# A change to a kernel

A Trainium2 kernel in raw Bass. Each change is traced through the code before it is run; then its result is given, and at the end why.

## The inputs

From the reference program:

~~~python
kernel_name = 'mk_xattn_ffn_d1_seqx_r4_336b1c'
~~~

The reference program's inputs, by name, type and shape:

~~~text
x: float32 [8, 256, 256]
ctx_1024: float32 [8, 256, 256]
L0_xattn_W_q: float32 [256, 256]
L0_xattn_W_k: float32 [256, 256]
L0_xattn_W_v: float32 [256, 256]
L0_xattn_b_v: float32 [256]
L0_xattn_W_o: float32 [256, 256]
L0_xattn_b_o: float32 [256]
L0_ffn_wg: float32 [256, 8]
L0_ffn_w1: float32 [8, 256, 1024]
L0_ffn_b1: float32 [8, 1024]
L0_ffn_w2: float32 [8, 1024, 256]
L0_ffn_b2: float32 [8, 256]
~~~

## The kernel

This version passes the check below. Parts that the changes do not touch are left out, as marked.

~~~python
import struct
from contextlib import ExitStack
import concourse.bass as bass
from concourse import mybir
P = 128
F32 = mybir.dt.float32
F32R = mybir.dt.float32r
BF16 = mybir.dt.bfloat16
I32 = mybir.dt.int32
U32 = mybir.dt.uint32
ALU = mybir.AluOpType
ACT = mybir.ActivationFunctionType
AX_X = mybir.AxisListType.X
HEADS = 16
HD = 16
HPG = 4
# ... lines 17 to 24 left out
EXPERTS = 8
TOPK = 2
BUFS = 3
# ... lines 28 to 35 left out
def attention(nc, sem, sb, persist, x, ctx_in, Wq, Wk, Wv, bv, Wo, bo, wg, w1, b1, w2, b2, xn_rows, out):
    B, S, D = x.shape
    x_all, ident, dl_all, expert_all, ps = (persist[k] for k in ("x_all", "ident", "dl_all", "expert_all", "ps"))
    raw1, raw2, b1_sb, b2_bc = (persist[k] for k in ("raw1", "raw2", "b1_sb", "b2_bc"))
    tri, onesb, in_slot, eq = (persist[k] for k in ("tri", "onesb", "in_slot", "eq"))
    iota_e, iota_s, iota_g, iota_k, iota_p = (persist[k] for k in ("iota_e", "iota_s", "iota_g", "iota_k", "iota_p"))
    started = persist["started"]
    weights_loaded, biases_loaded = persist["weights_loaded"], persist["biases_loaded"]
# ... lines 44 to 46 left out
    bank = [ps[:, 2, :], ps[:, 6, :]]
    first_bank = [ps[:, 3, :], ps[:, 4, :], ps[:, 5, :]]
    w_raw = sb("w_raw", [P, 4, 2, D], F32)
    w_hi = sb("w_hi", [P, 4, 2, D], F32R)
    w_lo = sb("w_lo", [P, 4, 2, D], F32R)
# ... lines 52 to 64 left out
    st2 = sb("st2", [P, 2, 6], F32)
    mv2 = sb("mv2", [P, 2, 2], F32)
    ve2 = sb("ve2", [P, 2, 2], F32)
    rs2 = sb("rs2", [P, 2, 2], F32)
    xT_hi = sb("xT_hi", [P, 2, S], F32R)
    xT_lo = sb("xT_lo", [P, 2, S], F32R)
    cT_hi = sb("cT_hi", [P, 2, S], F32R)
    cT_lo = sb("cT_lo", [P, 2, S], F32R)
    q_part = {c: sb(f"q_{c}", [P, 2, S], BF16) for c in "hml"}
# ... lines 74 to 81 stand in the diff
    nmT = sb("nmT", [2 * HEADS, S], BF16)
    PT = [sb(f"PT{g}", [P, HPG * (S + P)], F32) for g in range(2)]
    OT = sb("OT", [P, GROUPS, S], F32)
    rec = sb("rec", [P, 2, HEADS], F32)
    attn = sb("attn", [P, 2, HEADS, HD], F32)
    aT_hi = sb("aT_hi", [P, 2, S], F32R)
    aT_lo = sb("aT_lo", [P, 2, S], F32R)
    x2n = sb("x2n", [P, 2, D], F32)
    x2T = sb("x2T", [P, 2, S], F32)
    TILES = 2 * B
    EARLY = TILES - 2
    SLOTS = TOPK * TILES
# ... lines 94 to 96 left out
    base = sb("base", [P, EXPERTS, TOPK, EARLY], F32)
# ... lines 98 to 108 left out
    const_tmp, const_ready, ones_ready, v_padded = sem("const_tmp"), sem("const_ready"), sem("ones_ready"), sem("v_padded")
    w_hi_ready, w_lo_ready = sem("w_hi_ready"), sem("w_lo_ready")
    ln1_stats, ln1_pow, xn_ready, xbo_ready = sem("ln1_stats"), sem("ln1_pow"), sem("xn_ready"), sem("xbo_ready")
# ... lines 112 to 119 left out
    q_zeroed = [sem(f"q_zeroed{b}") for b in range(BUFS)]
    k_filled = [sem(f"k_filled{b}") for b in range(BUFS)]
    a_done, max_done, nm_ready, nmT_done, nmT_ready = (sem(n) for n in ("a_done", "max_done", "nm_ready", "nmT_done", "nmT_ready"))
    b_done, exp_done, mask_done, av_done, ot_ready = (sem(n) for n in ("b_done", "exp_done", "mask_done", "av_done", "ot_ready"))
    ott_done, rec_ready, norm_done = sem("ott_done"), sem("rec_ready"), sem("norm_done")
# ... lines 125 to 131 stand in the diff
    in_tile = [free[:, n * TOPK * EARLY * SLOTS:(n + 1) * TOPK * EARLY * SLOTS].rearrange("p (k t g) -> p k t g", k=TOPK, g=SLOTS) for n in range(2)]
    early_count = ps[:, 0, 0:EXPERTS * TOPK * EARLY].rearrange("p (n t) -> p n t", t=EARLY)
    late_count = ps[:, 0, EXPERTS * TOPK * EARLY:EXPERTS * TOPK * TILES].rearrange("p (n t) -> p n t", t=2)
# ... lines 135 to 141 stand in the diff
    def proj_part(s):
        return s + 2 < B
    def max_part(s):
        return -1 <= s < B - 1
    def score_part(s):
        return 0 <= s < B
# ... lines 148 to 164 left out
    with block:
        @block.sync
        def _(sp):
# ... lines 168 to 192 left out
            def stack_keys(s, to):
# ... lines 194 to 198 left out
                sp.wait_ge(k_l_ready, s + 3)
                stack(Ks[to], K_PARTS, "l", k_part["l"], k_stacked)
            def step(s):
                to = (s + 2) % BUFS
                if s + 4 < B:
                    sp.wait_ge(cT_lo_ready, s + 3)
                    load_context(s + 4)
                if proj_part(s):
                    if s + 2 >= BUFS:
                        sp.wait_ge(b_done, GROUPS * s)
                    for row in (stack_keys, stack_queries) if s < 0 else (stack_queries, stack_keys):
                        row(s, to)
                if out_part(s):
                    sp.wait_ge(x2n_ready, 2 * s)
                    sp.dma_start(xn_tiles[s - 1], x2n[:, :, :]).then_inc(x2n_stored, 16)
                    sp.dma_start(out_tiles[s - 1], x_all[:, bass.ds(2 * (s - 1), 2), :]).then_inc(x2_stored, 16)
# ... lines 215 to 221 stand in the diff
        def _(pool):
            pool.memset(ident[:, :], 1.0).then_inc(const_tmp, 1)
            pool.wait_ge(const_tmp, 1)
            pool.affine_select(ident[:, :], ident[:, :], [[-1, P]], ALU.is_equal, 0.0, base=0, channel_multiplier=1).then_inc(const_ready, 1)
# ... lines 226 to 229 left out
            def fill_keys(b):
                pool.memset(Ks[b][:, :, :].rearrange("p h t -> p (h t)").bitcast(F32), ONES).then_inc(k_filled[b], 1)
            def zero_queries(b):
                pool.memset(Qs[b][:, :, :].rearrange("p h t -> p (h t)").bitcast(F32), 0.0).then_inc(q_zeroed[b], 1)
            def split_rest(rest, part, rest_ready, m_ready, l_ready, stacked, n):
# ... lines 235 to 239 left out
                pool.tensor_tensor(part["l"][:, :, :].rearrange("p a b -> p (a b)"), rest[:, :, :].rearrange("p a b -> p (a b)"),
                                   part["m"][:, :, :].rearrange("p a b -> p (a b)"), ALU.subtract).then_inc(l_ready, 1)
            def mask_constants():
                pool.memset(identb[:, :], 1.0).then_inc(const_tmp, 1)
                pool.memset(mask0[:, :, :], 0.0).then_inc(const_tmp, 1)
                pool.memset(mask1[:, :, :], 0.0).then_inc(const_tmp, 1)
                pool.wait_ge(const_tmp, 4)
                pool.affine_select(identb[:, :], identb[:, :], [[-1, P]], ALU.is_equal, 0.0, base=0, channel_multiplier=1).then_inc(const_ready, 1)
                pool.affine_select(mask1[:, :, :], mask1[:, :, :], [[0, 2], [-1, P]], ALU.is_gt, MASKED, base=0, channel_multiplier=1).then_inc(const_ready, 1)
                pool.affine_select(mask0[:, :, :], mask0[:, :, :], [[0, HPG], [-1, P]], ALU.is_gt, MASKED, base=0, channel_multiplier=1).then_inc(const_tmp, 1)
                pool.wait_ge(const_tmp, 5)
                pool.memset(mask0[0:1, :, 0:1], 0.0).then_inc(const_ready, 1)
            def routing_constants():
                exact = dict(allow_small_or_imprecise_dtypes=True)
                pool.memset(tri[:, :], 1.0).then_inc(const_tmp, 1)
                pool.memset(onesb[:, :], 1.0).then_inc(const_tmp, 1)
                pool.memset(carry[:, :, :, :], 1.0).then_inc(const_tmp, 1)
# ... lines 257 to 264 stand in the diff
            def powers(n, stats, mv, ve, rs, done):
                wait_alone(pool, started, stats, 4 * n + 4)
                pool.tensor_scalar(ve[:, 0, :], mv[:, :, 1], EPS, None, ALU.add).then_inc(done, 1)
                pool.tensor_scalar(ve[:, 1, :], mv[:, :, 0], -1.0, None, ALU.mult).then_inc(done, 1)
                wait_alone(pool, started, done, 4 * n + 2)
# ... lines 270 to 279 stand in the diff
                pool.wait_ge(xn_ready, 2 * (n + 1))
                if first(n, 1):
                    pool.wait_ge(small_loaded, 48)
                xs = x_all[:, bass.ds(2 * n, 2), :]
                pool.tensor_tensor(xs, xs, bo_bc[:, :].unsqueeze(1).broadcast_to([P, 2, D]), ALU.add).then_inc(xbo_ready, 1)
            def mask(s, g):
                wait_alone(pool, started, exp_done, GROUPS * s + g + 1)
                p0 = PT[g % 2][:, 0:HPG * S].rearrange("p (h i) -> p h i", h=HPG)
                p1 = PT[g % 2][:, HPG * S:].rearrange("p (h i) -> p h i", h=HPG)
                pool.affine_select(p0[:, :, 0:1], p0[:, :, 0:1], [[0, HPG], [0, 1]], ALU.is_ge, 0.0, base=0, channel_multiplier=-1)
                pool.affine_select(p0[:, :, 1:P], p0[:, :, 1:P], [[0, HPG], [1, P - 1]], ALU.is_gt, 0.0, base=1, channel_multiplier=-1).then_inc(mask_done, 1)
                pool.affine_select(p1, p1, [[0, HPG], [1, P]], ALU.is_gt, 0.0, base=0, channel_multiplier=-1).then_inc(mask_done, 1)
            def split_context(s):
# ... lines 293 to 295 left out
                pool.tensor_tensor(cT_lo[:, :, :].rearrange("p a b -> p (a b)"), c_sb[s % 2][:, :, :].rearrange("p a b -> p (a b)"),
                                   cT_hi[:, :, :].rearrange("p a b -> p (a b)").bitcast(F32), ALU.subtract).then_inc(cT_lo_ready, 1)
# ... lines 298 to 301 left out
            def step(s):
# ... lines 303 to 305 left out
                    add_bias(s + 2)
                if score_part(s):
                    mask(s, 0)
# ... lines 309 to 317 stand in the diff
                    split_queries(s)
                    split_keys(s)
                if score_part(s):
                    mask(s, 2)
                if s + 3 < B:
# ... lines 323 to 346 left out
        def _(act):
# ... lines 348 to 408 left out
            def normalise_x2(s):
                act.wait_ge(ln2_pow, 4 * s)
                act.wait_ge(x2n_stored, 16 * s)
                normalise(x2n, s - 1, rs2, x2n_ready)
            def copy_x2(s):
                act.wait_ge(x2t_done, s)
                round_bank(x2T, bank[1]).then_inc(x2T_ready, 1)
            def early_rows():
# ... lines 417 to 422 stand in the diff
                    act.wait_ge(max_stacked, 16 * (s + 1))
                act.activation(nmT[:, :], bank[1][0:2 * HEADS, 0:S], ACT.Copy).then_inc(nmT_ready, 1)
                wait_alone(act, started, nmT_ready, s + 2)
                act.dma_start(Qs[(s + 1) % BUFS][ROWS:ROWS + 2, :, :], nmT[:, :]).then_inc(max_stacked, 16)
            def step(s):
                if B - 3 < s < B:
# ... lines 429 to 438 left out
                        values(s, 0)
                        exp(s, 3)
                    if out_part(s):
# ... lines 442 to 449 stand in the diff
                        round_context(s)
                    if out_part(s):
                        round_attention(s)
                    if s == B:
# ... lines 454 to 505 left out
        def _(dve):
# ... lines 507 to 514 left out
            def split_weights(n):
                dve.wait_ge(w_hi_ready, WEIGHT_ORDER.index(n) + 1)
                dve.tensor_tensor(weight(n, w_lo), weight(n, w_raw), weight(n, w_hi).bitcast(F32), ALU.subtract).then_inc(w_lo_ready, 1)
# ... lines 518 to 562 left out
            def add_output(s):
                x2 = x_all[:, bass.ds(2 * (s - 1), 2), :]
                dve.wait_ge(op_done, s)
                dve.wait_ge(xbo_ready, s)
                dve.tensor_tensor(x2, bank[1].rearrange("p (t m) -> p t m", t=2), x2, ALU.add).then_inc(x2_ready, 1)
                wait_alone(dve, started, x2_ready, s)
                norm_stats(x2, st2, mv2, ln2_stats, s - 1)
# ... lines 570 to 583 left out
            def split_maxima(s):
# ... lines 585 to 589 left out
                dve.tensor_tensor(nm_s[:, :, 1, :], nm[:, :, :], nm_s[:, :, 0, :], ALU.subtract).then_inc(nm_ready, 1)
            def split_x(s):
                split_lo(xT_lo, xT_hi, bank[0], xT_hi_ready, s + 3, xT_lo_ready)
# ... lines 593 to 597 left out
            def early_onehot():
                dve.wait_ge(top_used, 3 * (B - 1))
                dve.tensor_tensor(onehot[:, :, :, :], expert_all[:, :, 0:EARLY].unsqueeze(1).broadcast_to([P, EXPERTS, TOPK, EARLY]),
                                  iota_e[:, :].unsqueeze(2).unsqueeze(3).broadcast_to([P, EXPERTS, TOPK, EARLY]), ALU.is_equal).then_inc(onehot_ready, 1)
# ... lines 602 to 617 stand in the diff
                                  iota_g[:, :].unsqueeze(1).unsqueeze(1).broadcast_to([P, TOPK, EARLY, SLOTS]), ALU.is_equal).then_inc(eq_ready, 1)
            def early_slots(k, n):
                cols = slice(n * EARLY // 2, (n + 1) * EARLY // 2)
                dve.tensor_tensor(in_slot[:, k, cols, :], spart[:, k, cols].unsqueeze(2).broadcast_to([P, EARLY // 2, P]),
                                  iota_s[:, :].unsqueeze(1).broadcast_to([P, EARLY // 2, P]), ALU.is_equal).then_inc(in_slot_ready, 1)
# ... lines 623 to 632 left out
            def step(s):
# ... lines 634 to 655 left out
                elif s == B:
                    early_onehot()
                    normalise(s, 0)
                    normalise(s, 1)
# ... lines 660 to 667 stand in the diff
                    logits(s)
                elif s == 0:
                    maxima(s, 0)
# ... lines 671 to 676 left out
                    split_weights(3)
                    dve.memset(x2n[:, :, :], 0.0).then_inc(x2n_stored, 16)
# ... lines 679 to 741 left out
        def _(pe):
# ... lines 743 to 760 left out
            def b_scores(s, g):
# ... lines 762 to 770 left out
                for hh in range(HPG):
                    h = HPG * g + hh
                    last = pe.matmul(prob_score[:, HPG * S + hh * P:HPG * S + (hh + 1) * P], Ks[s % BUFS][:, h, P:S], Qs[s % BUFS][:, h, P:S],
                                     start=True, stop=True)
                last.then_inc(b_done, 1)
            def values(s, g):
# ... lines 777 to 783 left out
                for hh in range(HPG):
# ... lines 785 to 787 left out
                    last = pe.matmul(out[:, P:S], V[s % 2][:, 1, h, :], PT[g % 2][:, HPG * S + hh * P:HPG * S + (hh + 1) * P],
                                     start=False, stop=True)
                last.then_inc(av_done, 1)
            def turn_values(s, t):
# ... lines 792 to 799 left out
                for g in range(GROUPS):
                    last = pe.transpose(bank[1 - t][:, g * P:(g + 1) * P], OT[:, g, t * P:(t + 1) * P], ident[:, :])
                last.then_inc(ott_done, 1)
            def turn(to, tile, done):
                for k in range(2):
# ... lines 805 to 810 stand in the diff
                    pe.wait_ge(norm_done, 2 * s)
                elif s == 0:
                    pe.wait_ge(q_rest_ready, 2)
# ... lines 814 to 817 left out
                turn(bank[0], lambda t: xn[:, t, :], tx_done)
            def turn_attention(s):
                pe.wait_ge(norm_done, 2 * s)
                turn(bank[1], lambda t: attn[:, t].rearrange("p h d -> p (h d)"), at_done)
            def turn_x2(s):
                pe.wait_ge(x2n_ready, 2 * s)
                if proj_part(s):
                    pe.wait_ge(q_rest_ready, s + 3)
                turn(bank[1], lambda t: x2n[:, t, :], x2t_done)
            def turn_maxima(s):
# ... lines 828 to 832 left out
                for t in range(2):
                    last = pe.matmul(bank[1][0:2 * HEADS, t * P:(t + 1) * P], nm_s[:, t].rearrange("p a h -> p (a h)"), identb[:, :],
                                     start=True, stop=True)
                last.then_inc(nmT_done, 1)
            def project_turned(to, n, hi, lo, done):
                for f in range(2):
                    m = 0
                    for k in range(2):
                        for w, a in ((w_hi, hi), (w_lo, hi), (w_hi, lo)):
                            m += 1
                            last = pe.matmul(to[:, f * S:(f + 1) * S], w[:, n, k, f * P:(f + 1) * P], a[:, k, :],
                                             start=(m == 1), stop=(m == 6))
                last.then_inc(done, 1)
            def project(to, n, hi, lo, done):
                for t in range(2):
                    m = 0
                    for k in range(2):
                        for a, w in ((hi, w_hi), (lo, w_hi), (hi, w_lo)):
                            m += 1
                            last = pe.matmul(to[:, t * D:(t + 1) * D], a[:, k, t * P:(t + 1) * P], w[:, n, k, :],
# ... lines 853 to 873 left out
                project(values_bank(s), 2, cT_hi, cT_lo, v_done)
            def outputs(s):
                pe.wait_ge(aT_lo_ready, s)
# ... lines 877 to 882 stand in the diff
                    pe.wait_ge(small_loaded, 48)
                if proj_part(s):
                    pe.wait_ge(k_rest_ready, s + 3)
                elif max_part(s):
                    pe.wait_ge(v_ready, s + 2)
                for t in range(2):
                    for k in range(2):
                        last = pe.matmul(bank[0][:, t * EXPERTS:(t + 1) * EXPERTS], x2T[:, k, t * P:(t + 1) * P],
                                         wg_sb[:, k, :], start=(k == 0), stop=(k == 1))
                last.then_inc(rt_done, 1)
            def early_counts():
                pe.wait_ge(onehot_ready, 1)
                pe.wait_ge(max_done, UNITS * B)
# ... lines 896 to 898 left out
                pe.wait_ge(onehot_ready, 2)
                pe.matmul(early_count[:, :, 1:EARLY], onesb[:, :], sums[:, :, 0:EARLY - 1], start=False, stop=True, skip_group_check=True)
                for t in range(2):
# ... lines 902 to 909 stand in the diff
                        last = pe.matmul(ps[:, 1, k * SLOTS:(k + 1) * SLOTS], in_slot[:, k, t, :], in_tile[which][:, k, t, :],
                                         start=(k == 0 and t == 0 and which == 0), stop=True, skip_group_check=True)
                if k == 1 and n == 1:
                    last.then_inc(early_done, 1)
            def step(s):
                if s == B:
# ... lines 916 to 927 stand in the diff
                    a_scores(s, 0)
                    queries(s)
                    b_scores(s, 0)
# ... lines 931 to 1049 left out
            turn_x(0)
            a_scores(-1, 5)
            turn_maxima(-1)
# ... lines 1053 to 1059 stand in the diff
    assert CAP == TOPK * T // E
    ST = CAP // P
    SLOTS = E * ST
    ident, dl_all, expert_all, ps = (persist[k] for k in ("ident", "dl_all", "expert_all", "ps"))
    raw1, raw2, b1_sb, b2_bc = (persist[k] for k in ("raw1", "raw2", "b1_sb", "b2_bc"))
    tri, onesb, in_slot, eq = (persist[k] for k in ("tri", "onesb", "in_slot", "eq"))
    iota_e, iota_s, iota_g, iota_k, iota_p = (persist[k] for k in ("iota_e", "iota_s", "iota_g", "iota_k", "iota_p"))
    weights_loaded, biases_loaded, started = (persist[k] for k in ("weights_loaded", "biases_loaded", "started"))
    onehot = sb("late_onehot", [P, E, TOPK, 2], BF16)
    base = sb("late_base", [P, E, TOPK, 2], F32)
# ... lines 1070 to 1073 left out
    in_tile = [sb(f"late_in_tile{n}", [P, TOPK, 2, SLOTS], BF16) for n in range(2)]
    empty = sb("empty", [P, SLOTS], F32)
    second = sb("second", [P, SLOTS], F32)
    row = sb("row", [P, SLOTS], F32)
    adj = sb("adj", [P, SLOTS], F32)
    ratio = sb("ratio", [P, TILES], F32)
    den = sb("den", [P, TILES], F32)
    gates = sb("gates", [P, TOPK, TILES], F32)
    part = sb("part", [P, 3, KT], BF16)
    rest = sb("rest", [P, 2, KT], F32)
    in_gate = sb("in_gate", [P, KT, 3, SLOTS], BF16)
    slot_gate = sb("slot_gate", [P, SLOTS], F32)
    gather_idx = sb("gather_idx", [P, SLOTS], I32)
# ... lines 1087 to 1096 stand in the diff
    hr = [sb(f"hr{c}", [P, CAP], F32) for c in range(2)]
    h_hi = [sb(f"h_hi{c}", [P, CAP], F32R) for c in range(4)]
    h_lo = [sb(f"h_lo{c}", [P, CAP], F32R) for c in range(4)]
    Yb = sb("Yb", [P, ST, D], F32)
    Y = [sb(f"Y{q}", [P, ST, D], F32) for q in range(2)]
    counted, placed_a, placed_b, table_done = sem("counted"), sem("placed_a"), sem("placed_b"), sem("table_done")
    placed_k, ratio_ready = sem("placed_k"), sem("ratio_ready")
    gate_parts, in_gate_ready, gate_table_done, slot_gate_ready = (sem(n) for n in ("gate_parts", "in_gate_ready", "gate_table_done", "slot_gate_ready"))
    biased = sem("biased")
    gidx_ready, sidx_ready = sem("gidx_ready"), sem("sidx_ready")
# ... lines 1107 to 1113 stand in the diff
    xt_bank = ps[:, 0:2, :]
    h_bank = [ps[:, 2, :], ps[:, 3, :], ps[:, 4, :], ps[:, 7, :]]
    y_bank = [ps[:, 5, :], ps[:, 6, :]]
    last_bank = [ps[:, 5, 0:D], ps[:, 6, 0:D], ps[:, 0, 0:D], ps[:, 1, 0:D]]
    def half_of(small, spare, e, c):
# ... lines 1119 to 1121 left out
    def h_hi_of(e, c):
        return half_of(h_hi, w1_hi[0], e, c)
# ... lines 1124 to 1138 left out
    with block:
# ... lines 1140 to 1157 left out
        def _(pool):
# ... lines 1159 to 1176 left out
            tiles = iota_k[:, :].rearrange("p (k t) -> p k t", k=TOPK)[:, :, EARLY:].unsqueeze(3).broadcast_to([P, TOPK, 2, SLOTS])
# ... lines 1178 to 1185 left out
        def _(act):
            act.activation(ratio[:, :], dl_all[:, :], ACT.Exp).then_inc(ratio_ready, 1)
            def split_weights(e, q, it):
                act.wait_ge(weights_loaded[q], 32 * (it + 1))
                if not (isinstance(e, int) and e < 2):
                    act.wait_ge(f2_part, C * (e - 1))
                for k in range(2):
                    act.activation(w1_hi[q][:, k], raw1[q][:, k], ACT.Copy).then_inc(wh_ready, 1)
                for k in range(2):
                    act.activation(w2_hi[q][:, 4 * k:4 * k + 4], raw2[q][:, 4 * k:4 * k + 4], ACT.Copy).then_inc(wh_ready, 1)
            def turn_rows(e, q):
# ... lines 1197 to 1199 left out
                for k in range(2):
                    act.activation(XT_hi[q][:, k, :], xt_bank[:, k, :], ACT.Copy).then_inc(xt_hi_ready, 1)
            def step(e, q, it):
                act.wait_ge(biases_loaded[q], 32 * (it + 1))
                for c in range(C):
                    act.wait_ge(h_done, C * e + c + 1)
                    if c >= 2:
                        act.wait_ge(hl_ready, C * e + c - 1)
                    elif not (isinstance(e, int) and e < 1):
                        act.wait_ge(hl_ready, C * e + c - 1)
                    act.activation(hr[c % 2][:, :], h_bank[c % 4], ACT.Relu, bias=b1_sb[q][:, c:c + 1]).then_inc(hr_ready, 1)
                    if c == 1 and not static(e, E - 1):
                        split_weights(e + 1, 1 - q, it + q)
                if not static(e, E - 1):
                    turn_rows(e + 1, 1 - q)
# ... lines 1215 to 1221 stand in the diff
        def _(dve):
            chain = [0]
            def then(ins):
# ... lines 1225 to 1227 left out
            queue = expert_all[:, :, EARLY:]
            then(dve.tensor_tensor(onehot[:, :, :, :], queue.unsqueeze(1).broadcast_to([P, E, TOPK, 2]),
                                   iota_e[:, :].unsqueeze(2).unsqueeze(3).broadcast_to([P, E, TOPK, 2]), ALU.is_equal))
# ... lines 1231 to 1235 left out
            then(dve.tensor_scalar(c3[:, :, :], pos[:, :, :], float(P), None, ALU.is_ge))
            for n in range(2, ST):
                then(dve.scalar_tensor_tensor(c3[:, :, :], pos[:, :, :], float(n * P), c3[:, :, :], ALU.is_ge, ALU.add))
            then(dve.scalar_tensor_tensor(grp[:, :, :], queue, float(ST), c3[:, :, :], ALU.mult, ALU.add))
            dve.tensor_tensor(eq[:, :, EARLY:, :], grp[:, :, :].unsqueeze(3).broadcast_to([P, TOPK, 2, SLOTS]),
                              iota_g[:, :].unsqueeze(1).unsqueeze(1).broadcast_to([P, TOPK, 2, SLOTS]), ALU.is_equal).then_inc(placed_b, 1)
            then(dve.scalar_tensor_tensor(spart[:, :, :], c3[:, :, :], -float(P), pos[:, :, :], ALU.mult, ALU.add))
            dve.tensor_tensor(in_slot[:, :, EARLY:, :], spart[:, :, :].unsqueeze(3).broadcast_to([P, TOPK, 2, P]),
                              iota_s[:, :].unsqueeze(1).unsqueeze(1).broadcast_to([P, TOPK, 2, P]), ALU.is_equal).then_inc(placed_b, 1)
            dve.wait_ge(table_done, 1)
# ... lines 1246 to 1255 stand in the diff
                    dve.tensor_tensor(w1_lo[q][:, n], raw1[q][:, n], w1_hi[q][:, n].bitcast(F32), ALU.subtract).then_inc(wl_ready, 1)
                else:
                    k = n - 2
                    dve.tensor_tensor(w2_lo[q][:, 4 * k:4 * k + 4], raw2[q][:, 4 * k:4 * k + 4],
                                      w2_hi[q][:, 4 * k:4 * k + 4].bitcast(F32), ALU.subtract).then_inc(wl_ready, 1)
            def turn_rows(e, q):
                for k in range(2):
                    dve.wait_ge(xt_hi_ready, 2 * e + k + 1)
                    dve.tensor_tensor(XT_lo[q][:, k, :], xt_bank[:, k, :], XT_hi[q][:, k, :].bitcast(F32), ALU.subtract).then_inc(xt_lo_ready, 1)
            def step(e, q, it):
                for c in range(C):
                    dve.wait_ge(hr_ready, C * e + c + 1)
                    if not (e < 1 and c < 4) and not (e == E - 1 and c >= 4):
                        dve.wait_ge(f2_part, C * e + c - 3)
# ... lines 1270 to 1288 left out
                if e == E - 1:
                    for j in range(ST):
                        dve.wait_ge(last_y_done, j + 1)
                        dve.tensor_tensor(Yb[:, j, :], last_bank[j], b2_bc[q][:, :], ALU.add).then_inc(biased, 1)
                        wait_alone(dve, started, biased, 2 * e + j + 1)
                        dve.tensor_scalar(Y[q][:, j, :], Yb[:, j, :], slot_gate[:, ST * e + j:ST * e + j + 1], None, ALU.mult).then_inc(y_ready, 1)
                    return
                dve.wait_ge(f2_part, C * (e + 1))
                for n in range(2):
                    dve.tensor_tensor(Yb[:, 2 * n:2 * n + 2, :], y_bank[n].rearrange("p (j m) -> p j m", j=2),
                                      b2_bc[q][:, :].unsqueeze(1).broadcast_to([P, 2, D]), ALU.add).then_inc(biased, 1)
                for j in range(ST):
# ... lines 1301 to 1308 stand in the diff
            then(dve.tensor_tensor(gates[:, 1, :], gates[:, 0, :], ratio[:, :], ALU.mult))
            left = gates[:, :, :].rearrange("p k t -> p (k t)")
            for n in range(3):
                dve.tensor_copy(part[:, n, :], left).then_inc(gate_parts, 1)
                if n < 2:
                    dve.wait_ge(gate_parts, 2 * n + 1)
                    dve.tensor_tensor(rest[:, n, :], left, part[:, n, :], ALU.subtract).then_inc(gate_parts, 1)
# ... lines 1316 to 1320 left out
        def _(pe):
# ... lines 1322 to 1327 left out
            for k in range(TOPK):
                for t in range(2):
                    for which in range(2):
                        last = pe.matmul(ps[:, 1, k * SLOTS:(k + 1) * SLOTS], in_slot[:, k, EARLY + t, :], in_tile[which][:, k, t, :],
                                         start=False, stop=True, skip_group_check=True)
            last.then_inc(table_done, 1)
            def turn_rows(e, q, it):
                if isinstance(e, int) and e < 1:
                    pe.wait_ge(gidx_ready, 1)
                else:
                    pe.wait_ge(xt_lo_ready, 2 * e)
                for j in range(ST):
                    pe.wait_ge(gathered[q][j], 16 * (it + 1))
                    for k in range(2):
                        last = pe.transpose(xt_bank[:, k, j * P:(j + 1) * P], Xg[q][:, j, k * P:(k + 1) * P], ident[:, :])
                last.then_inc(xt_done, 1)
            def step(e, q, it):
                def layer1(c):
                    if c == 0:
                        pe.wait_ge(wl_ready, 4 * (e + 1))
                    if not (isinstance(e, int) and e < 1 and c < 4):
                        pe.wait_ge(hr_ready, C * e + c - 3)
# ... lines 1350 to 1352 left out
                    for k in range(2):
                        if c == 0:
                            pe.wait_ge(xt_lo_ready, 2 * e + k + 1)
                        for w, a in ((w1_hi, XT_hi), (w1_lo, XT_hi), (w1_hi, XT_lo)):
                            n += 1
                            last = pe.matmul(h_bank[c % 4], w[q][:, k, c, :], a[q][:, k, :], start=(n == 1), stop=(n == 6))
                    last.then_inc(h_done, 1)
                def layer2(c):
# ... lines 1361 to 1363 left out
                    for j in range(ST):
                        for n, (a, w) in enumerate(((h_hi, w2_hi), (h_lo, w2_hi), (h_hi, w2_lo))):
                            last = pe.matmul(y_bank[j // 2][:, (j % 2) * D:(j % 2 + 1) * D], a[c % 4][:, j * P:(j + 1) * P], w[q][:, c, :],
                                             start=(c == 0 and n == 0 and j % 2 == 0), stop=(c == C - 1 and n == 2), skip_group_check=True)
                    last.then_inc(f2_part, 1)
                def last_layer2(j):
                    for c in range(C):
# ... lines 1371 to 1374 left out
                        for n, (a, w) in enumerate(((h_hi_of, w2_hi), (h_lo_of, w2_hi), (h_hi_of, w2_lo))):
                            last = pe.matmul(last_bank[j], a(e, c)[:, j * P:(j + 1) * P], w[q][:, c, :],
# ... lines 1377 to 1387 left out
                for c in range(C):
# ... lines 1389 to 1391 left out
                    if c == C - 4 and isinstance(e, int) and e < 1:
                        pe.wait_ge(in_gate_ready, 3)
                        pe.wait_ge(hr_ready, 5)
                        for n in range(KT):
                            k, t = divmod(n, TILES)
                            last = pe.matmul(h_bank[0][:, k * 3 * SLOTS:(k + 1) * 3 * SLOTS], in_slot[:, k, t, :], in_gate[:, n].rearrange("p a g -> p (a g)"),
                                             start=(n == 0), stop=True, skip_group_check=True)
                        last.then_inc(gate_table_done, 1)
# ... lines 1400 to 1403 left out
def program(nc, x, ctx_1024, Wq, Wk, Wv, bv, Wo, bo, wg, w1, b1, w2, b2, out):
    B, S, D = x.shape
    T = B * S
    C = w1.shape[2]
    KT = TOPK * T // P
    with ExitStack() as ctx:
        def sem(name):
# ... lines 1411 to 1417 stand in the diff
            "dl_all": sb("dl_all", [P, T // P], F32),
            "expert_all": sb("expert_all", [P, TOPK, T // P], F32),
            "tri": sb("tri", [P, P], BF16),
            "onesb": sb("onesb", [P, P], BF16),
            "in_slot": sb("in_slot", [P, TOPK, T // P, P], BF16),
            "eq": sb("eq", [P, TOPK, T // P, TOPK * T // P], BF16),
            "iota_e": sb("iota_e", [P, EXPERTS], F32),
            "iota_s": sb("iota_s", [P, P], BF16),
            "iota_g": sb("iota_g", [P, TOPK * T // P], BF16),
            "iota_k": sb("iota_k", [P, KT], F32),
            "iota_p": sb("iota_p", [P, 1], F32),
            "raw1": [sb(f"raw1_{q}", [P, 2, C, P], F32) for q in range(2)],
            "raw2": [sb(f"raw2_{q}", [P, C, D], F32) for q in range(2)],
# ... lines 1431 to 1436 stand in the diff
        }
        for part, args in ((attention, (x, ctx_1024, Wq, Wk, Wv, bv, Wo, bo, wg, w1, b1, w2, b2, xn_rows, out)),
                           (experts, (out, w1, b1, w2, b2, xn_rows))):
            with ExitStack() as own:
                part(nc, sem, lambda n, s, d: own.enter_context(nc.sbuf_tensor(n, s, d)), persist, *args)
# ... lines 1442 to 1468 left out
~~~

## The check

Each version is built for the chip and then run in the instruction-level simulator with its race detector on. The run must end, and the outputs must be finite and agree with the reference within bounds. A version can fail by a data race, a semaphore race, a deadlock, NaN or inf, wrong values, a read of memory that it has not written, or a refusal by the build. The simulator fills memory that was never written with NaN and refuses most reads of bytes that still belong to an earlier tile.

## Change 1, to the kernel above

~~~diff
--- before.py
+++ after.py
@@ -74,8 +74,14 @@
     k_part = {c: sb(f"k_{c}", [P, 2, S], BF16) for c in "hml"}
     q_rest = sb("q_rest", [P, 2, S], F32)
     k_rest = sb("k_rest", [P, 2, S], F32)
-    Qs = [sb(f"Qs{b}", [P, HEADS, S], BF16) for b in range(BUFS)]
-    Ks = [sb(f"Ks{b}", [P, HEADS, S], BF16) for b in range(BUFS)]
+    w1_hi, w1_lo, w2_hi, w2_lo = (persist[k] for k in ("w1_hi0", "w1_lo0", "w2_hi0", "w2_lo0"))
+    wh_ready, wl_ready = persist["wh_ready"], persist["wl_ready"]
+    def stacked_in(flat):
+        return flat.bitcast(BF16).rearrange("p (h t) -> p h t", h=HEADS)
+    Qs = [stacked_in(w2_hi[:, :, :].rearrange("p c m -> p (c m)")), sb("Qs1", [P, HEADS, S], BF16), sb("Qs2", [P, HEADS, S], BF16)]
+    Ks = [stacked_in(w1_lo[:, :, :, :].rearrange("p k c j -> p (k c j)")), stacked_in(w2_lo[:, :, :].rearrange("p c m -> p (c m)")),
+          stacked_in(w1_hi[:, :, :, :].rearrange("p k c j -> p (k c j)"))]
+    assert (B - 1) % BUFS == 1
     V = [sb(f"V{q}", [P, 2, HEADS, VW], F32) for q in range(2)]
     nm = sb("nm", [P, 2, HEADS], F32)
     nm_s = sb("nm_s", [P, 2, 2, HEADS], BF16)
@@ -125,7 +131,8 @@
     at_done, aT_hi_ready, aT_lo_ready, op_done = sem("at_done"), sem("aT_hi_ready"), sem("aT_lo_ready"), sem("op_done")
     x2_ready, ln2_stats, ln2_pow, x2n_ready, x2n_stored = (sem(n) for n in ("x2_ready", "ln2_stats", "ln2_pow", "x2n_ready", "x2n_stored"))
     x2t_done, x2T_ready, rt_done, lg_ready, top_ready, top_used = (sem(n) for n in ("x2t_done", "x2T_ready", "rt_done", "lg_ready", "top_ready", "top_used"))
-    x2_stored = sem("x2_stored")
+    x2_stored, last_out = sem("x2_stored"), sem("last_out")
+    spare_row = sem("spare_row")
     chained, onehot_ready, counted, eq_ready, in_slot_ready, in_tile_ready, early_done = (
         sem(n) for n in ("early_chained", "early_onehot", "early_counted", "early_eq", "early_in_slot", "early_in_tile", "early_done"))
     free = Qs[(B - 3) % BUFS][:, :, :].rearrange("p h t -> p (h t)")
@@ -135,7 +142,7 @@
     x_tiles = x.rearrange("b (t p) m -> p (b t) m", p=P)
     ctx_tiles = ctx_in.rearrange("b (k p) t -> b p k t", p=P)
     out_tiles = out.rearrange("b (t p) m -> b p t m", p=P)
-    xn_tiles = xn_rows.rearrange("(b t p) m -> b p t m", t=2, p=P)
+    xn_tiles = xn_rows[1:, :].rearrange("(b t p) m -> b p t m", t=2, p=P)
     def steps(step):
         for s in range(B + 1):
             step(s)
@@ -215,7 +222,9 @@
             step(-2)
             step(-1)
             sp.dma_start(x_all[:, 6:, :], x_tiles[:, 6:, :]).then_inc(x_loaded, 16)
+            sp.dma_start(xn_rows[0:1, :], bo.rearrange("(a n) -> a n", a=1)).then_inc(spare_row, 16)
             steps(step)
+            sp.wait_ge(spare_row, 16)
             sp.wait_ge(x2n_stored, 16 * (B + 1))
             sp.wait_ge(x2_stored, 16 * B)
         @block.gpsimd
@@ -257,8 +266,8 @@
                 pool.iota(iota_e[:, :], [[1, EXPERTS]], base=0, channel_multiplier=0, **exact).then_inc(const_tmp, 1)
                 pool.iota(iota_s[:, :], [[1, P]], base=0, channel_multiplier=0, **exact).then_inc(const_tmp, 1)
                 pool.iota(iota_g[:, :], [[1, iota_g.shape[1]]], base=0, channel_multiplier=0, **exact).then_inc(const_tmp, 1)
-                pool.iota(iota_k[:, :], [[0, TOPK], [P, TILES]], base=P, channel_multiplier=0, **exact).then_inc(const_tmp, 1)
-                pool.iota(iota_p[:, :], [[1, 1]], base=0, channel_multiplier=1, **exact).then_inc(const_tmp, 1)
+                pool.iota(iota_k[:, :], [[0, TOPK], [P, TILES]], base=0, channel_multiplier=0, **exact).then_inc(const_tmp, 1)
+                pool.iota(iota_p[:, :], [[1, 1]], base=1, channel_multiplier=1, **exact).then_inc(const_tmp, 1)
                 pool.wait_ge(const_tmp, 8)
                 pool.affine_select(tri[:, :], tri[:, :], [[1, P]], ALU.is_gt, 0.0, base=0, channel_multiplier=-1).then_inc(const_tmp, 1)
                 pool.memset(carry[:, :, :, 0:1], 0.0).then_inc(const_tmp, 1)
@@ -270,10 +279,18 @@
                 pool.tensor_tensor(rs[:, 0, :], ve[:, 0, :], half[:, :], ALU.pow).then_inc(done, 1)
                 wait_alone(pool, started, done, 4 * n + 3)
                 pool.tensor_tensor(rs[:, 1, :], ve[:, 1, :], rs[:, 0, :], ALU.mult).then_inc(done, 1)
-            def early_tiles():
+            def early_tiles(k):
                 pool.wait_ge(eq_ready, 1)
-                tiles = iota_k[:, :].rearrange("p (k t) -> p k t", k=TOPK)[:, :, 0:EARLY].unsqueeze(3).broadcast_to([P, TOPK, EARLY, SLOTS])
-                pool.tensor_tensor(in_tile[1], eq[:, :, 0:EARLY, :], tiles, ALU.mult).then_inc(in_tile_ready, 1)
+                tiles = iota_k[:, k * TILES:k * TILES + EARLY].unsqueeze(2).broadcast_to([P, EARLY, SLOTS])
+                pool.tensor_tensor(in_tile[1][:, k], eq[:, k, 0:EARLY, :], tiles, ALU.mult).then_inc(in_tile_ready, 1)
+            def first_weights():
+                for n in range(4):
+                    pool.wait_ge(wh_ready, n + 1)
+                    if n < 2:
+                        pool.tensor_tensor(w1_lo[:, n], raw1[0][:, n], w1_hi[:, n].bitcast(F32), ALU.subtract).then_inc(wl_ready, 1)
+                    else:
+                        half_of = slice(4 * n - 8, 4 * n - 4)
+                        pool.tensor_tensor(w2_lo[:, half_of], raw2[0][:, half_of], w2_hi[:, half_of].bitcast(F32), ALU.subtract).then_inc(wl_ready, 1)
             def norm_powers(n):
                 powers(n, ln1_stats, mv1[n % 2], ve1[n % 2], rs1[n % 2], ln1_pow)
             def add_bias(n):
@@ -309,9 +326,12 @@
                 if B - 3 < s < B:
                     mask(s, 1)
                 if s == B:
-                    early_tiles()
+                    first_weights()
+                    early_tiles(0)
                 if out_part(s):
                     powers(s - 1, ln2_stats, mv2, ve2, rs2, ln2_pow)
+                if s == B:
+                    early_tiles(1)
                 if score_part(s) and not B - 3 < s < B:
                     mask(s, 1)
                 if proj_part(s):
@@ -417,6 +437,13 @@
                 act.wait_ge(eq_ready, 1)
                 for k in range(TOPK):
                     act.activation(in_tile[0][:, k], eq[:, k, 0:EARLY, :], ACT.Copy, scale=iota_p[:, 0:1]).then_inc(in_tile_ready, 1)
+            def first_weights(lo, hi):
+                act.wait_ge(weights_loaded[0], 32)
+                for n in range(lo, hi):
+                    if n < 2:
+                        act.activation(w1_hi[:, n], raw1[0][:, n], ACT.Copy).then_inc(wh_ready, 1)
+                    else:
+                        act.activation(w2_hi[:, 4 * n - 8:4 * n - 4], raw2[0][:, 4 * n - 8:4 * n - 4], ACT.Copy).then_inc(wh_ready, 1)
             def copy_maxima(s):
                 act.wait_ge(nmT_done, s + 2)
                 if not first(s, 0):
@@ -442,8 +469,12 @@
                         copy_x2(s)
                     if max_part(s):
                         copy_maxima(s)
+                    else:
+                        first_weights(0, 3)
                     if score_part(s):
                         values(s, 1)
+                    if s == B - 1:
+                        first_weights(3, 4)
                     prefetch(s - (B - 2) + 2)
                 else:
                     if proj_part(s) and s > 0:
@@ -602,16 +633,25 @@
                 dve.wait_ge(onehot_ready, 1)
                 dve.tensor_tensor_scan(up_to[:, :, :, :].rearrange("p e k t -> p (e k t)"), carry[:, :, :, :].rearrange("p e k t -> p (e k t)"),
                                        onehot[:, :, :, :].rearrange("p e k t -> p (e k t)"), 0.0, ALU.mult, ALU.add).then_inc(onehot_ready, 1)
+            def add_last(t):
+                x2 = x_all[:, 2 * (B - 1) + t, :]
+                dve.wait_ge(last_out, t + 1)
+                dve.wait_ge(xbo_ready, B)
+                dve.tensor_tensor(x2, bank[1 - t][:, 0:D], x2, ALU.add).then_inc(x2_ready, 1)
+                dve.wait_ge(x2_ready, B + t)
+                dve.bn_stats(st2[:, t, :], x2).then_inc(ln2_stats, 1)
+                dve.wait_ge(ln2_stats, 4 * (B - 1) + 2 * t + 1)
+                dve.bn_aggr(mv2[:, t, :], st2[:, t, :]).then_inc(ln2_stats, 1)
             def early_positions():
                 dve.wait_ge(counted, 1)
                 then(dve.tensor_tensor(base[:, :, :, :].rearrange("p e k t -> p (e k t)"), early_count.rearrange("p n t -> p (n t)"),
                                        onehot[:, :, :, :].rearrange("p e k t -> p (e k t)"), ALU.mult))
                 then(dve.tensor_reduce(pos[:, :, :].rearrange("p k t -> p (k t)"), base[:, :, :, :].rearrange("p e k t -> p (k t) e"), AX_X, ALU.add))
                 then(dve.tensor_scalar(pos[:, 1, :], pos[:, 1, :], -1.0, float(CAP - 1), ALU.mult, ALU.add))
+            def early_groups():
                 then(dve.tensor_scalar(c3[:, :, :], pos[:, :, :], float(P), None, ALU.is_ge))
                 for n in range(2, CAP // P):
                     then(dve.scalar_tensor_tensor(c3[:, :, :], pos[:, :, :], float(n * P), c3[:, :, :], ALU.is_ge, ALU.add))
-            def early_groups():
                 then(dve.scalar_tensor_tensor(spart[:, :, :], c3[:, :, :], -float(P), pos[:, :, :], ALU.mult, ALU.add))
                 then(dve.scalar_tensor_tensor(grp[:, :, :], expert_all[:, :, 0:EARLY], float(CAP // P), c3[:, :, :], ALU.mult, ALU.add))
                 dve.tensor_tensor(eq[:, :, 0:EARLY, :], grp[:, :, :].unsqueeze(3).broadcast_to([P, TOPK, EARLY, SLOTS]),
@@ -660,8 +700,10 @@
                     early_positions()
                     split_attention(s)
                     early_groups()
+                    add_last(0)
+                    add_last(1)
+                    dve.wait_ge(ln2_pow, 4 * B)
                     early_slots(0, 0)
-                    add_output(s)
                     early_slots(0, 1)
                     early_slots(1, 0)
                     early_slots(1, 1)
@@ -805,6 +847,12 @@
                     for t in range(2):
                         last = pe.transpose(to[:, k * S + t * P:k * S + (t + 1) * P], tile(t)[:, k * P:(k + 1) * P], ident[:, :])
                 last.then_inc(done, 1)
+            def turn_last(tile, ready, done):
+                for t in range(2):
+                    pe.wait_ge(ready, 2 * B - 1 + t)
+                    for k in range(2):
+                        last = pe.transpose(bank[1][:, k * S + t * P:k * S + (t + 1) * P], tile(t)[:, k * P:(k + 1) * P], ident[:, :])
+                last.then_inc(done, 1)
             def turn_x(s):
                 pe.wait_ge(xn_ready, 2 * (s + 3))
                 if out_part(s):
@@ -877,6 +925,16 @@
                 if s == 1:
                     pe.wait_ge(w_lo_ready, 4)
                 project(bank[1], 3, aT_hi, aT_lo, op_done)
+            def last_outputs():
+                pe.wait_ge(aT_lo_ready, B)
+                pe.wait_ge(norm_done, 2 * B)
+                for t in range(2):
+                    m = 0
+                    for k in range(2):
+                        for a, w in ((aT_hi, w_hi), (aT_lo, w_hi), (aT_hi, w_lo)):
+                            m += 1
+                            last = pe.matmul(bank[1 - t][:, 0:D], a[:, k, t * P:(t + 1) * P], w[:, 3, k, :], start=(m == 1), stop=(m == 6))
+                    last.then_inc(last_out, 1)
             def router(s):
                 pe.wait_ge(x2T_ready, s)
                 if first(s, 2):
@@ -902,8 +960,8 @@
                     last = pe.matmul(late_count[:, :, t], onesb[:, :], sums[:, :, EARLY - 1], start=False, stop=True, skip_group_check=True)
                 last.then_inc(counted, 1)
             def early_table(k, n):
-                if k == 0 and n == 0:
-                    pe.wait_ge(in_tile_ready, 3)
+                if n == 0:
+                    pe.wait_ge(in_tile_ready, 3 + k)
                 pe.wait_ge(in_slot_ready, 2 * k + n + 1)
                 for t in range(n * EARLY // 2, (n + 1) * EARLY // 2):
                     for which in range(2):
@@ -916,12 +974,12 @@
                     turn_values(s, 0)
                     turn_values(s, 1)
                     early_counts()
-                    turn_attention(s)
-                    outputs(s)
+                    turn_last(lambda t: attn[:, t].rearrange("p h d -> p (h d)"), norm_done, at_done)
+                    last_outputs()
+                    turn_last(lambda t: x2n[:, t, :], x2n_ready, x2t_done)
                     early_table(0, 0)
+                    router(s)
                     early_table(0, 1)
-                    turn_x2(s)
-                    router(s)
                     early_table(1, 0)
                     early_table(1, 1)
                 elif s == 0:
@@ -1053,7 +1111,7 @@
             steps(step)
 def experts(nc, sem, sb, persist, out, w1, b1, w2, b2, xn_rows):
     E, D, C, _ = w1.shape
-    T = xn_rows.shape[0]
+    T = xn_rows.shape[0] - 1
     TILES = T // P
     KT = TOPK * TILES
     EARLY = TILES - 2
@@ -1087,10 +1145,10 @@
     scatter_idx = sb("scatter_idx", [P, SLOTS], I32)
     gate_sum = sb("gate_sum", [P, TOPK, SLOTS], F32)
     gate_two = sb("gate_two", [P, SLOTS], F32)
-    w1_hi = [sb(f"w1_hi{q}", [P, 2, C, P], F32R) for q in range(2)]
-    w1_lo = [sb(f"w1_lo{q}", [P, 2, C, P], F32R) for q in range(2)]
-    w2_hi = [sb(f"w2_hi{q}", [P, C, D], F32R) for q in range(2)]
-    w2_lo = [sb(f"w2_lo{q}", [P, C, D], F32R) for q in range(2)]
+    w1_hi = [persist["w1_hi0"], sb("w1_hi1", [P, 2, C, P], F32R)]
+    w1_lo = [persist["w1_lo0"], sb("w1_lo1", [P, 2, C, P], F32R)]
+    w2_hi = [persist["w2_hi0"], sb("w2_hi1", [P, C, D], F32R)]
+    w2_lo = [persist["w2_lo0"], sb("w2_lo1", [P, C, D], F32R)]
     Xg = [sb(f"Xg{q}", [P, ST, D], F32) for q in range(2)]
     XT_hi = [sb(f"XT_hi{q}", [P, 2, CAP], F32R) for q in range(2)]
     XT_lo = [sb(f"XT_lo{q}", [P, 2, CAP], F32R) for q in range(2)]
@@ -1107,7 +1165,7 @@
     gathered = [[sem(f"gathered{q}_{j}") for j in range(ST)] for q in range(2)]
     scattered = [sem(f"scattered{q}") for q in range(2)]
     xt_done, xt_hi_ready, xt_lo_ready = sem("xt_done"), sem("xt_hi_ready"), sem("xt_lo_ready")
-    wh_ready, wl_ready = sem("wh_ready"), sem("wl_ready")
+    wh_ready, wl_ready = persist["wh_ready"], persist["wl_ready"]
     h_done, hr_ready, hh_ready, hl_ready = sem("h_done"), sem("hr_ready"), sem("hh_ready"), sem("hl_ready")
     f2_part, last_y_done, y_ready = sem("f2_part"), sem("last_y_done"), sem("y_ready")
     late_count = ps[:, 0, E * TOPK * EARLY:E * TOPK * TILES].rearrange("p (n t) -> p n t", t=2)
@@ -1215,7 +1273,6 @@
             act.wait_ge(placed_b, 1)
             act.activation(in_tile[0][:, :, :, :].rearrange("p k t g -> p k (t g)"), eq[:, :, EARLY:, :].rearrange("p k t g -> p k (t g)"),
                            ACT.Copy, scale=iota_p[:, 0:1]).then_inc(placed_k, 1)
-            split_weights(0, 0, 0)
             turn_rows(0, 0)
             steps(step)(act)
         @block.vector
@@ -1246,10 +1303,10 @@
             first_table, second_table = ps[:, 1, 0:SLOTS], ps[:, 1, SLOTS:2 * SLOTS]
             then(dve.tensor_scalar(empty[:, :], first_table, 0.0, None, ALU.is_equal))
             then(dve.tensor_tensor(second[:, :], empty[:, :], second_table, ALU.mult))
+            dve.tensor_tensor(gather_idx[:, :], second[:, :], first_table, ALU.add).then_inc(gidx_ready, 1)
             then(dve.tensor_tensor(row[:, :], second[:, :], first_table, ALU.add))
-            dve.tensor_scalar(gather_idx[:, :], row[:, :], -float(P), 0.0, ALU.add, ALU.max).then_inc(gidx_ready, 1)
             then(dve.tensor_scalar(adj[:, :], row[:, :], 0.0, 1e6, ALU.is_equal, ALU.mult))
-            dve.scalar_tensor_tensor(scatter_idx[:, :], row[:, :], -float(P), adj[:, :], ALU.add, ALU.add).then_inc(sidx_ready, 1)
+            dve.scalar_tensor_tensor(scatter_idx[:, :], row[:, :], -1.0, adj[:, :], ALU.add, ALU.add).then_inc(sidx_ready, 1)
             def weights_part(e, q, n):
                 dve.wait_ge(wh_ready, 4 * e + n + 1)
                 if n < 2:
@@ -1301,8 +1358,6 @@
                     if j % 2 == 0:
                         wait_alone(dve, started, biased, 2 * e + j // 2 + 1)
                     dve.tensor_scalar(Y[q][:, j, :], Yb[:, j, :], slot_gate[:, bass.ds(ST * e + j, 1)], None, ALU.mult).then_inc(y_ready, 1)
-            for n in range(4):
-                weights_part(0, 0, n)
             dve.wait_ge(ratio_ready, 1)
             then(dve.tensor_scalar(den[:, :], ratio[:, :], 1.0, None, ALU.add))
             then(dve.reciprocal(gates[:, 0, :], den[:, :]))
@@ -1411,7 +1466,7 @@
             return ctx.enter_context(nc.semaphore(name))
         def sb(name, shape, dt):
             return ctx.enter_context(nc.sbuf_tensor(name, shape, dt))
-        xn_rows = nc.dram_tensor("xn_rows", [T, D], F32, kind="Internal").ap()
+        xn_rows = nc.dram_tensor("xn_rows", [1 + T, D], F32, kind="Internal").ap()
         persist = {
             "x_all": sb("x_all", [P, T // P, D], F32),
             "ident": sb("ident", [P, P], F32),
@@ -1431,6 +1486,12 @@
             "b1_sb": [sb(f"b1_sb{q}", [P, C], F32) for q in range(2)],
             "b2_bc": [sb(f"b2_bc{q}", [P, D], F32) for q in range(2)],
             "ps": ctx.enter_context(nc.psum_tensor("ps", [P, 8, 512], F32)),
+            "w1_hi0": sb("w1_hi0", [P, 2, C, P], F32R),
+            "w1_lo0": sb("w1_lo0", [P, 2, C, P], F32R),
+            "w2_hi0": sb("w2_hi0", [P, C, D], F32R),
+            "w2_lo0": sb("w2_lo0", [P, C, D], F32R),
+            "wh_ready": sem("wh_ready"),
+            "wl_ready": sem("wl_ready"),
             "weights_loaded": [sem(f"weights_loaded{q}") for q in range(2)],
             "biases_loaded": [sem(f"biases_loaded{q}") for q in range(2)],
             "started": sem("started"),
~~~

### Trace

1. The hunks, in order.
- Qs[0] and all of Ks become bf16 views of persistent w2_hi, w1_lo, w2_lo, w1_hi; an assert on B is added.
- Semaphores `last_out` and `spare_row` are new.
- `xn_tiles` skips row 0. SP fills row 0 from `bo`.
- iota_k base goes P→0, iota_p base 0→1.
- Pool: `early_tiles(k)`, and `first_weights` for the lo parts.
- Act: `first_weights` for the hi parts, at s = B-1.
- DVE: `add_last`; `early_groups` takes over the c3 lines; a wait on ln2_pow.
- PE: `turn_last`, `last_outputs`, `in_tile_ready` at 3 + k, a new order at s = B.
- Experts: T from the longer xn_rows; weight slot 0 from persist; `split_weights(0, 0, 0)` and the DVE parts for e = 0 removed; `gather_idx` moved ahead of `row`.
- program(): xn_rows gains a row; four weight buffers and two semaphores join persist.

2. Sizes. last_bank has four entries, so ST = 4, CAP = 512, T = 2048, B = 8, TILES = 16, EARLY = 14, SLOTS = 32. The assert gives 7 % 3 = 1, true. A Qs buffer is 16·256 bf16 = 8 KiB per partition. With C = 8, w2_hi is 8·256·4 = 8 KiB and w1_hi is 2·8·128·4 = 8 KiB, so the views fit. Attention swaps 32 KiB of its own for 32 KiB of persist, and experts likewise, so the totals do not grow.

3. Are the aliased buffers overwritten too early? Step 5 uses index 2, step 6 index 0, step 7 index 1. Act at s = 7 writes w1_hi (Ks[2], last used in step 5) and w2_hi (Qs[0], last used in step 6). Act ran `exp(6, 3)` earlier, which consumes the scores of step 6, and PE starts and completes matmuls in order, so both are free. Pool writes w1_lo (Ks[0], step 6) and w2_lo (Ks[1], step 7) at s = 8, after masks that wait on `exp_done` of step 7. `free` is Qs[2], still its own tensor. Stacking ends with `s + 2 < B`, so no later stack DMA writes these views.

4. Does `act.wait_ge(weights_loaded[0], 32)` precede its own loads? The step calls `prefetch(2)` at s = 6 and `prefetch(3)` at s = 7, the latter after the wait. The body is left out; numbering from 0 suggests slot 0 comes first, but it cannot be checked.

5. wh_ready and wl_ready. Act gives wh 1..4, pool gives wl 1..4 after each. In experts PE waits `wl_ready` 4·1 for e = 0, and DVE's parts for e = 1 wait wh 5 and up. Act makes those after `h_done`, hence after PE's wait. Counts agree.

6. `add_last`. Before it x2_ready is 7, so t = 0 makes 8 and t = 1 makes 9, with waits 8 and 9. ln2_stats starts at 28: bn_stats 29, wait 29, aggr 30, bn_stats 31, wait 31, aggr 32. Pool's `powers(7)` waits 32. No count is lost. `bank[1 - t]` puts t = 0 in PSUM bank 6 and t = 1 in bank 2, so DVE reading one does not meet PE writing the other. PE's next write of bank 6 waits x2n_ready 15, which follows ln2_pow and both additions. `last_outputs` waits aT_lo_ready 8 before it overwrites the turned attention, and norm_done 16 before bank 2.

7. `turn_last` on attn waits norm_done 15, then 16. Tile 0 came from bank 6, already read by `normalise(s, 0)`; tile 1 is read from bank 2. No overlap.

8. Can the wait at 3 on `in_tile_ready` be met by different increments? Act gives two, pool one, and pool's second comes after `powers(7)`. PE reaches the wait after x2n_ready 16, which follows pool's first through ln2_pow. Act's pair is placed before the last normalisation as far as `if s == B:` shows; that call's line is left out. Any three of the four, taken in engine order, still include the k = 0 part from each engine, so the data is right. The wait at 4 needs all four.

9. Index arithmetic. A token t·128 + p gives (p + 1) + 128·t, with p + 1 at most 128 and multiples of 128 up to 1920, exact in bf16. An empty slot gives 0 and gathers row 0, filled from `bo` and waited for by `spare_row`. Scatter uses row - 1, or 999999 where empty. The last row is 2048 of 2049; any bounds argument on the gather is left out.

10. The moved gather index. The new order on DVE is:
`dve.tensor_tensor(gather_idx[:, :], second[:, :], first_table, ALU.add).then_inc(gidx_ready, 1)`
`then(dve.tensor_tensor(row[:, :], second[:, :], first_table, ALU.add))`
`first_table` is `ps[:, 1, 0:SLOTS]`, PSUM bank 1. Before the change `row` was the last reader of the table and gidx_ready was raised after it, so that semaphore also freed the bank. Now it is raised with one PSUM read still to come.

11. Who writes bank 1 next? `xt_bank = ps[:, 0:2, :]`. PE's `turn_rows(0, ...)` does `pe.wait_ge(gidx_ready, 1)`, then `pe.wait_ge(gathered[q][j], 16 * (it + 1))`, then transposes into `xt_bank[:, k, ...]`, k = 1 being bank 1. For j = 0 these are columns 0..127, which include the bytes of first_table. Does anything else order `row` before it? The gathers need the gather index; sidx_ready, raised after `row`, serves the scatter index. In the printed lines no other engine waits on the chain count in `then`. The pool lines that issue the gathers are left out, but the e < 1 branch names only gidx_ready as its guard.

12. Could DVE order close it? The increment on gidx_ready marks completion of the `gather_idx` instruction, not of the next one. The Trainium skill's PSUM page says engine-attached updates fire on that instruction's completion, and that two engines on one bank and quadrant must be kept apart by semaphore. The gather is slow, so in practice `row` is long done, but that is timing and no order. The read and the transpose stay unordered.

13. Weighing. Aliasing, counts and indices close on the printed lines; prefetch order and a gather bound remain unseen. The open fault is DVE's `row` read of PSUM bank 1 against PE's first transposes there, present on every schedule as a missing order. The forecast is a data race.

Verdict before the run: it fails with a data race (chance of passing: 25 in 100).

### Result

The version failed with a data race.

~~~text
PsumBankConflict: PSUM bank conflict (core 0): PE WRITE(ps) and the earlier DVE READ(ps) both use PSUM bank 1, partitions 0-31, and nothing orders them: the earlier instruction is DVE instruction #361 and engine PE is only synchronized with DVE instructions through #360.
Prior Instruction I-4457 : DVE TensorTensor out=[dt.float32@row_set:[[32, 128], [1, 32]]] in=[dt.float32@second_set:[[32, 128], [1, 32]], dt.float32@ps_set+512:[[4096, 128], [1, 32]]] op=AluOpType.add  update:S[placed_a]++1
Current Instruction I-5007 :  PE Matmult out=[dt.float32@ps_set+512:[[4096, 128], [1, 128]]] in=[dt.float32@ident_set:[[128, 128], [1, 128]], dt.float32@Xg0_set+128:[[1024, 128], [1, 128]]] start_tensor_calc=True stop_tensor_calc=True is_transpose=True tile_size=(128, 128) tile_position=(0, 0) 
~~~

## Trying a fix

Steps 10 to 12 found it: I-4457, counting on `placed_a`, is the `row` add reading `ps_set+512`; I-5007 is the PE transpose of `Xg0` there. `gidx_ready` covers DVE only through #360, so one repair is to leave no table read after it. Taking `row` from `gather_idx` does that.

~~~diff
--- before.py
+++ after.py
@@ -1305,5 +1305,6 @@
             then(dve.tensor_tensor(second[:, :], empty[:, :], second_table, ALU.mult))
             dve.tensor_tensor(gather_idx[:, :], second[:, :], first_table, ALU.add).then_inc(gidx_ready, 1)
-            then(dve.tensor_tensor(row[:, :], second[:, :], first_table, ALU.add))
+            dve.wait_ge(gidx_ready, 1)
+            then(dve.tensor_copy(row[:, :], gather_idx[:, :]))
             then(dve.tensor_scalar(adj[:, :], row[:, :], 0.0, 1e6, ALU.is_equal, ALU.mult))
             dve.scalar_tensor_tensor(scatter_idx[:, :], row[:, :], -1.0, adj[:, :], ALU.add, ALU.add).then_inc(sidx_ready, 1)
~~~

The `gather_idx` add becomes the last read of PSUM bank 1 before PE's transposes, and its own increment frees the bank. DVE waits for that increment before reading the int32 result. The indices are integers up to 2048, so the copy to float32 is exact, and the number of chained instructions stays the same. No buffer is added. The remaining risk is a later fault that the stop hid, in the left-out gather bound or in the reused weight slots. Chance of passing: 80 in 100.

The patched version passed the check.

The simulator reports no race in the patched version, which was not run on a chip. The body of `then` is left out; that it makes DVE wait for the copy before the next line reads `row` is taken from its use. The patch cures the fault: `row` no longer reads PSUM. `gather_idx` stays first; the change's second PSUM addition is given up for an SBUF copy, and DVE now waits for `gather_idx` before it. Putting the `row` addition back ahead of `gather_idx` would also mend it, at the cost of the earlier index.

## Why change 1 failed

The deciding rule, stated by the message and by the Trainium skill's PSUM page: two engines on one bank and quadrant need an order. Before the change `row` came first and the instruction that raised `gidx_ready` consumed it, so the same wait also freed the bank.

On a chip such an overlap would raise `PSUM_COLLISION`. A gather DMA lies between, so `row` has probably finished; that is timing, not order, and was not run.

The trace in hindsight. The forecast was right. Steps 10 to 12 decided it, and they hold; the message confirms the pair.

Step 4 guessed the prefetch numbering; steps 3, 8, 9 and 11 leaned on left-out lines (the mask of group 3, the last normalisation, a gather bound, the pool gathers). The patched version keeps all of that unchanged, so the check settles those doubts for its run: no deadlock, no wrong values. For step 11, the message confirms that nothing else ordered the pair.

To carry over. When an instruction that raises a semaphore is moved ahead of another access to the same buffer, in SBUF or in PSUM, check whether a waiter relied on that semaphore to free the buffer before overwriting it. In PSUM the accesses of two engines need an order whenever they share a bank and quadrant, whichever bytes they touch.
